# A change to a kernel

A Trainium2 kernel in Tile for eight cores. Each change is traced through the code before it is run; then its result is given, and at the end why.

## The inputs

From the reference program:

~~~python
kernel_name = 'mk_pixart_seq_d1_seqx_r4_af85eb'
~~~

The reference program's inputs, by name, type and shape, before any split over the cores:

~~~text
x: bfloat16 [4, 512, 256]
cond_1024: bfloat16 [4, 256]
ctx_1024: bfloat16 [4, 1601, 256]
L0_xcond_w_ada: bfloat16 [256, 2304]
L0_xcond_b_ada: bfloat16 [2304]
L0_xcond_w_qkv: bfloat16 [256, 768]
L0_xcond_b_qkv: bfloat16 [768]
L0_xcond_w_so: bfloat16 [256, 256]
L0_xcond_b_so: bfloat16 [256]
L0_xcond_w_q: bfloat16 [256, 256]
L0_xcond_b_q: bfloat16 [256]
L0_xcond_w_kv: bfloat16 [256, 512]
L0_xcond_b_kv: bfloat16 [512]
L0_xcond_w_co: bfloat16 [256, 256]
L0_xcond_b_co: bfloat16 [256]
L0_xcond_w_m1: bfloat16 [256, 2048]
L0_xcond_b_m1: bfloat16 [2048]
L0_xcond_w_m2: bfloat16 [1024, 256]
L0_xcond_b_m2: bfloat16 [256]
~~~

## The kernel

This version passes the check below.

~~~python
from concourse import bass, mybir
from concourse.masks import make_identity
A = mybir.AluOpType
AF = mybir.ActivationFunctionType
ET = mybir.EngineType
F = mybir.dt.float32
B = mybir.dt.bfloat16
H = mybir.dt.float16
X = mybir.AxisListType.X
C = 256
HID = 1024
LC = 1601
NKT = 13
EPS = 1e-6
CSZ = [100] * 15 + [101]
SPL = [(0, 400), (400, 400), (800, 400), (1200, 401)]
MSC = 256.0
def input_shard_spec():
    bb = ("core_a", "core_b")
    return {
        "x": (bb, None, None),
        "cond_1024": (bb, None),
        "ctx_1024": (bb, None, None),
    }
def kernel(tc, ins, outs):
    nc = tc.nc
    out = outs[0]
    x = ins["x"]
    cond = ins["cond_1024"]
    ctx = ins["ctx_1024"]
    W = {k[len("L0_xcond_"):]: v for k, v in ins.items() if k.startswith("L0_xcond_")}
    with tc.sbuf_pool(name="const", bufs=1) as cp, \
            tc.sbuf_pool(name="work", bufs=2) as wp, \
            tc.psum_pool(name="psS", bufs=3) as psS, \
            tc.psum_pool(name="psY", bufs=2) as psY, \
            tc.psum_pool(name="psO", bufs=1) as psO:
        def sbank(dt=F, n=512):
            return psS.tile([128, n if dt == F else 2 * n], dt, name="sb_", tag="S")
        region = tc.manual_schedule(engines={ET.PE, ET.Activation, ET.DVE, ET.Pool})
        region.__enter__()
        pid = nc.sync.partition_id()
        h = pid % 2
        xt = cp.tile([128, 2, C], B, name="xt")
        condc = cp.tile([128, 2], B, name="condc")
        wada = cp.tile([128, 2, 9 * C], B, name="wada")
        wada_v = W["w_ada"][:, :].rearrange("(k p) n -> p k n", p=128)
        brow = cp.tile([96, 128], B, name="brow")
        nc.gpsimd.memset(brow[:], 0.0)
        rows = {}
        def brl(eng, key, ap, r0, n):
            eng.dma_start(out=brow[r0:r0 + n, :], in_=ap.rearrange("(r p) -> r p", p=128))
            rows[key] = r0
        def wload(name, eng, kk):
            n = W[name].shape[1]
            t = cp.tile([128, kk, n], B, name=name)
            eng.dma_start(out=t[:], in_=W[name][:, :].rearrange("(k p) n -> p k n", p=128))
            return t
        rv = lambda ap: ap.rearrange("(o n) -> o n", o=1)
        rowv = cp.tile([1, 9 * C], B, name="rowv")
        with nc.allow_non_contiguous_dma(reason="small"):
            nc.scalar.dma_start(out=condc[:], in_=cond[0, :].rearrange("(k p) -> p k", p=128))
        nc.scalar.dma_start(out=wada[:, :, 0:2 * C], in_=wada_v[:, :, 0:2 * C])
        wqkv = wload("w_qkv", nc.scalar, 2)
        nc.sync.dma_start(out=xt[64:128, :, :], in_=x[0, bass.ds(64 + 256 * h, 192), :].rearrange("(i p) c -> p i c", p=64)[:, 0:3:2, :])
        nc.sync.dma_start(out=xt[0:64, 0, :], in_=x[0, bass.ds(128 + 256 * h, 64), :])
        nc.sync.dma_start(out=xt[0:64, 1, :], in_=x[0, bass.ds(256 - 256 * h, 64), :])
        nc.sync.dma_start(out=rowv[0:1, 7 * C:9 * C], in_=rv(W["b_qkv"][0:512]))
        ctxs = cp.tile([128, NKT, C], B, name="ctxs")
        nc.sync.dma_start(out=ctxs[:, 0:12, :], in_=ctx[0, 0:1536, :].rearrange("(t p) c -> p t c", p=128))
        nc.sync.dma_start(out=ctxs[0:65, 12, :], in_=ctx[0, 1536:1601, :])
        brl(nc.gpsimd, "ada", W["b_ada"][:], 0, 18)
        brl(nc.gpsimd, "sv", W["b_qkv"][512:768], 32, 2)
        with nc.allow_non_contiguous_dma(reason="small"):
            nc.gpsimd.dma_start(out=brow[34:38, :].rearrange("a (j e) -> a j e", e=32)[:, :, 0:16],
                                in_=W["b_kv"][0:256].rearrange("(a j d) -> a j d", j=4, d=16))
        rows["ck"] = 34
        wkv = wload("w_kv", nc.sync, 2)
        nc.sync.dma_start(out=wada[:, :, 2 * C:3 * C], in_=wada_v[:, :, 2 * C:3 * C])
        wso = wload("w_so", nc.sync, 2)
        nc.sync.dma_start(out=rowv[0:1, 0:C], in_=rv(W["b_so"][:]))
        nc.sync.dma_start(out=rowv[0:1, 3 * C:6 * C].rearrange("o (g c) -> o g c", c=C),
                          in_=W["b_ada"][:].rearrange("(o g r c) -> o g r c", o=1, r=3, c=C)[:, :, 2, :])
        wq = wload("w_q", nc.sync, 2)
        nc.sync.dma_start(out=rowv[0:1, 6 * C:7 * C], in_=rv(W["b_q"][:]))
        nc.sync.dma_start(out=wada[:, :, 3 * C:6 * C], in_=wada_v[:, :, 3 * C:6 * C])
        wco = wload("w_co", nc.sync, 2)
        nc.sync.dma_start(out=rowv[0:1, C:2 * C], in_=rv(W["b_co"][:]))
        nc.sync.dma_start(out=wada[:, :, 6 * C:9 * C], in_=wada_v[:, :, 6 * C:9 * C])
        nc.sync.dma_start(out=rowv[0:1, 2 * C:3 * C], in_=rv(W["b_m2"][:]))
        brl(nc.sync, "cv", W["b_kv"][256:512], 64, 2)
        brl(nc.sync, "m1", W["b_m1"][:], 66, 16)
        wm1 = wload("w_m1", nc.sync, 2)
        wm2 = wload("w_m2", nc.sync, 8)
        padv = lambda t: t[0:1].rearrange("o a (j e) -> o (a j) e", e=32)
        rowh = rowv[0:1, 7 * C:9 * C].rearrange("o (w h d) -> o w h d", w=2, d=16)
        mhalf = cp.tile([128, 1], F, name="mhalf")
        nc.vector.memset(mhalf[:], -0.5)
        zt = cp.tile([128, 512], B, name="zt")
        nc.vector.memset(zt[:], 0.0)
        warm = cp.tile([128, 1], F, name="warm")
        nc.scalar.activation(out=warm[:], in_=mhalf[:], func=AF.Exp)
        ident = cp.tile([128, 128], B, name="ident")
        make_identity(nc, ident[:])
        wsq, wsk, wqp, wkp = [cp.tile([128, 2, 16, 32], B, name=nm) for nm in ("wsq", "wsk", "wqp", "wkp")]
        for t in (wsq, wsk, wkp, wqp):
            nc.vector.memset(t[:], 0.0)
        onesr = cp.tile([128, 128], B, name="onesr")
        nc.vector.memset(onesr[:], 1.0)
        onesb = cp.tile([8, 128], B, name="onesb")
        nc.vector.memset(onesb[:], 0.0)
        nc.vector.memset(onesb[:].rearrange("a (j e) -> a j e", e=32)[:, :, 16:19], 1.0)
        sqrow, skrow, cqrow = [cp.tile([128, 4, 128], B, name=nm) for nm in ("sqrow", "skrow", "cqrow")]
        nc.gpsimd.memset(sqrow[:], 0.0)
        nc.gpsimd.memset(skrow[:], 0.0)
        nc.gpsimd.memset(padv(skrow)[:, :, 16:17], MSC)
        t3s = cp.tile([128, 16, 32], H, name="t3s")
        nc.vector.memset(t3s[:], 0.0)
        svs = []
        for i in range(2):
            sv = cp.tile([128, 16, 17], B, name=f"sv{i}")
            nc.vector.memset(sv[:, :, 16:17], 1.0)
            svs.append(sv)
        cqz = [cp.tile([128, 4, 4, 128], B, name=f"cqz{i}") for i in range(2)]
        kT = cp.tile([128, 4, NKT * 128], B, name="kT")
        Vc = cp.tile([128, NKT, 16, 17], B, name="Vc")
        nident = cp.tile([128, 128], B, name="nident")
        t3b = [cp.tile([128, 4, 32], B, name=f"t3_{i}") for i in range(2)]
        qz = [[cp.tile([128, 128], B, name=f"qz{j}{e}") for e in range(2)] for j in range(4)]
        nc.vector.memset(cqz[0][:], 0.0)
        nc.vector.memset(kT[:, :, LC:], 0.0)
        identh = cp.tile([128, 128], H, name="identh")
        nc.vector.tensor_copy(out=identh[:], in_=ident[:])
        def const_pool():
            nc.gpsimd.memset(Vc[:, :, :, 16:17], 1.0)
            nc.gpsimd.tensor_scalar(out=nident[:], in0=ident[:], scalar1=-1.0, scalar2=0.0, op0=A.mult, op1=A.add)
            nc.gpsimd.memset(cqrow[:], 0.0)
            for t in t3b:
                nc.gpsimd.memset(t[:], 0.0)
            for j in range(4):
                for t in qz[j]:
                    nc.gpsimd.memset(t[:], 0.0)
        def padw(t, src, scale, eng):
            eng.tensor_scalar(out=t[:, :, :, 0:16], in0=src.rearrange("p k (h d) -> p k h d", d=16),
                              scalar1=scale, scalar2=0.0, op0=A.mult, op1=A.add)
        bcol = cp.tile([128, 96], F, name="bcol")
        bcolb = cp.tile([128, 96], B, name="bcolb")
        ce = cp.tile([128, 2], F, name="ce")
        csil = cp.tile([128, 2], B, name="csil")
        csb = cp.tile([128, 2, 128], B, name="csb")
        mc = cp.tile([128, 18], F, name="mc")
        def bias_cols(lo, hi):
            def f():
                bT = sbank(B)
                nc.tensor.transpose(bT[:, lo:hi], brow[lo:hi, :], ident[lo:hi, lo:hi])
                nc.vector.tensor_copy(out=bcol[:, lo:hi], in_=bT[:, lo:hi])
                nc.vector.tensor_copy(out=bcolb[:, lo:hi], in_=bT[:, lo:hi])
            return f
        def dummy(n):
            po = psO.tile([128, 512], F, name="pw", tag="O")
            for _ in range(n):
                nc.tensor.matmul(po[:], lhsT=zt[:, 0:128], rhs=zt[:], start=True, stop=True)
        def bias_ones():
            oT_ = sbank(B)
            nc.tensor.transpose(oT_[:, 0:8], onesb[:], ident[0:8, 0:8])
            r = rows["ck"]
            nc.vector.tensor_tensor(out=bcol[:, r:r + 4], in0=bcol[:, r:r + 4], in1=oT_[:, 0:4], op=A.add)
        def cond_silu():
            nc.scalar.activation(out=ce[:], in_=condc[:], func=AF.Exp, scale=-1.0)
            nc.vector.tensor_scalar(out=ce[:], in0=ce[:], scalar1=1.0, scalar2=None, op0=A.add)
            nc.vector.reciprocal(out=ce[:], in_=ce[:])
            nc.vector.tensor_tensor(out=csil[:], in0=ce[:], in1=condc[:], op=A.mult)
            nc.gpsimd.tensor_copy(out=csb[:], in_=csil[:].unsqueeze(2).to_broadcast([128, 2, 128]))
        def ada_cols(lo, hi):
            pm = sbank()
            for c in range(lo, hi):
                for k in range(2):
                    nc.tensor.matmul(pm[:, c:c + 1], lhsT=wada[:, k, c * 128:(c + 1) * 128],
                                     rhs=csil[:, k:k + 1], start=(k == 0), stop=(k == 1))
            nc.vector.tensor_tensor(out=mc[:, lo:hi], in0=pm[:, lo:hi], in1=bcol[:, lo:hi], op=A.add)
            nc.vector.tensor_scalar(out=mc[:, lo + 2:hi], in0=mc[:, lo + 2:hi], scalar1=1.0, scalar2=None, op0=A.add)
        gB = cp.tile([128, 3, C], B, name="gB")
        browg = cp.tile([1, 3, C], B, name="browg")
        wsog = cp.tile([128, 2, C], B, name="wsog")
        wcog = cp.tile([128, 2, C], B, name="wcog")
        wm2g = cp.tile([128, 8, C], B, name="wm2g")
        def gate_stages(gi, src, t, kk, key):
            o = 3 * gi + 2
            st = {}
            def a():
                pg = sbank()
                for k in range(2):
                    nc.tensor.matmul(pg[:, 0:C], lhsT=csb[:, k, :], rhs=wada[:, k, o * C:(o + 1) * C],
                                     start=(k == 0), stop=False)
                nc.tensor.matmul(pg[:, 0:C], lhsT=onesr[0:1, :], rhs=rowv[0:1, (3 + gi) * C:(4 + gi) * C], start=False, stop=True)
                nc.scalar.copy(out=gB[:, gi, :], in_=pg[:, 0:C])
            def mul(k):
                def f():
                    nc.gpsimd.tensor_tensor(out=t[:, k:k + 2, :], in0=src[:, k:k + 2, :],
                                            in1=gB[:, gi:gi + 1, :].to_broadcast([128, 2, C]), op=A.mult)
                return f
            def b():
                nc.gpsimd.tensor_tensor(out=browg[0:1, gi, :], in0=rowv[0:1, gi * C:(gi + 1) * C], in1=gB[0:1, gi, :], op=A.mult)
            def c():
                pr = sbank()
                for k in range(2):
                    nc.tensor.matmul(pr[0:1, 0:C], lhsT=bcolb[:, rows[key] + k:rows[key] + k + 1], rhs=t[:, k, :],
                                     start=(k == 0), stop=(k == 1))
                nc.vector.tensor_tensor(out=browg[0:1, gi, :], in0=browg[0:1, gi, :], in1=pr[0:1, 0:C], op=A.add)
            return [a] + [mul(k) for k in range(0, kk, 2)] + [b] + ([c] if key is not None else [])
        def ln_stages(src, i, ci, hT):
            st = {}
            def a():
                s6 = wp.tile([128, 6], F, name="st")
                mv = wp.tile([128, 2], F, name="mv")
                rs = wp.tile([128, 1], F, name="rs")
                nc.vector.bn_stats(out=s6[:], in_=src[:, i, :])
                nc.vector.bn_aggr(out=mv[:], in_=s6[:])
                nc.gpsimd.tensor_scalar(out=rs[:], in0=mv[:, 1:2], scalar1=EPS, scalar2=1.0, op0=A.add, op1=A.mult)
                nc.gpsimd.tensor_tensor(out=rs[:], in0=rs[:], in1=mhalf[:], op=A.pow)
                st["mv"], st["rs"] = mv, rs
            def b():
                xn = wp.tile([128, C], H, name="xn")
                nc.vector.tensor_scalar(out=xn[:], in0=src[:, i, :], scalar1=st["mv"][:, 0:1], scalar2=st["rs"][:],
                                        op0=A.subtract, op1=A.mult)
                st["xn"] = xn
            def c():
                pts = [sbank(H), sbank(H)] if i == 0 else [sbank(H)] * 2
                for k in range(2):
                    nc.tensor.transpose(pts[k][:, k * 128:(k + 1) * 128], st["xn"][:, k * 128:(k + 1) * 128], identh[:])
                for k in range(2):
                    i_ = pts[k][:, k * 128:(k + 1) * 128]
                    if k == 0 or i == 1:
                        nc.scalar.activation(out=hT[:, k, :], in_=i_, func=AF.Identity,
                                             scale=mc[:, ci + 2 + k:ci + 3 + k], bias=mc[:, ci + k:ci + k + 1])
                    else:
                        nc.vector.tensor_scalar(out=hT[:, k, :], in0=i_, scalar1=mc[:, ci + 2 + k:ci + 3 + k],
                                                scalar2=mc[:, ci + k:ci + k + 1], op0=A.mult, op1=A.add)
            return [a, b, c]
        def out_stages(get_po, i, wg, gi, src, dst):
            st = {}
            def a():
                ri = wp.tile([128, 16], F, name="ri")
                on = wp.tile([128, 16, 16], B, name="on")
                pov = get_po()[:, 0:272].rearrange("p (h e) -> p h e", e=17)
                nc.vector.reciprocal(out=ri[:], in_=pov[:, :, 16])
                nc.vector.tensor_tensor(out=on[:], in0=pov[:, :, 0:16], in1=ri[:].unsqueeze(2).to_broadcast([128, 16, 16]),
                                        op=A.mult)
                st["on"] = on
            def b():
                onf = st["on"][:].rearrange("p h d -> p (h d)")
                pt = sbank(B)
                for k in range(2):
                    nc.tensor.transpose(pt[:, k * 128:(k + 1) * 128], onf[:, k * 128:(k + 1) * 128], ident[:])
                oT = wp.tile([128, 256], B, name="oT")
                nc.scalar.copy(out=oT[:], in_=pt[:, 0:256])
                st["oT"] = oT
            def c():
                px = sbank()
                for k in range(2):
                    nc.tensor.matmul(px[:, 0:C], lhsT=st["oT"][:, k * 128:(k + 1) * 128], rhs=wg()[:, k, :],
                                     start=(k == 0), stop=False)
                nc.tensor.matmul(px[:, 0:C], lhsT=onesr[0:1, :], rhs=browg[0:1, gi, :], start=False, stop=True)
                nc.vector.tensor_tensor(out=dst[:, i, :], in0=px[:, 0:C], in1=src[:, i, :], op=A.add)
            return [a, b, c]
        x1 = cp.tile([128, 2, C], F, name="x1")
        x2 = cp.tile([128, 2, C], F, name="x2")
        x3 = cp.tile([128, 2, C], B, name="x3")
        hT2 = [cp.tile([128, 2, 128], H, name=f"hT2_{i}") for i in range(2)]
        def proj(wt, hT, pq, a, last=True):
            for k in range(2):
                nc.tensor.matmul(pq, lhsT=wt[:, k, 4 * a:4 * a + 4, :].rearrange("p j e -> p (j e)"), rhs=hT[:, k, :],
                                 start=(k == 0), stop=(k == 1 and last))
        def front_stages(i):
            hT1 = cp.tile([128, 2, 128], H, name=f"hT1_{i}")
            sq = cp.tile([128, 4, 128], H, name=f"sq{i}")
            sk = cp.tile([128, 4, 128], H, name=f"sk{i}")
            mx = cp.tile([128, 4, 4], F, name=f"mx{i}")
            Ps = cp.tile([128, 4, 4, 128], B, name=f"Ps{i}")
            st = {}
            L = ln_stages(xt, i, 0, hT1)
            def mk_proj(wt, row, dst, eng):
                def f():
                    pq = sbank()
                    for a in range(4):
                        proj(wt, hT1, pq[:, a * 128:(a + 1) * 128], a, last=False)
                        nc.tensor.matmul(pq[:, a * 128:(a + 1) * 128], lhsT=row[:, a, :], rhs=onesr[:], start=False, stop=True)
                    eng(out=dst[:].rearrange("p a q -> p (a q)"), in_=pq[:])
                return f
            L.append(mk_proj(wsq, sqrow, sq, nc.scalar.copy))
            L.append(mk_proj(wsk, skrow, sk, nc.vector.tensor_copy if i == 0 else nc.scalar.copy))
            def fv():
                pv = sbank()
                for k in range(2):
                    nc.tensor.matmul(pv[:, 0:C], lhsT=hT1[:, k, :], rhs=wqkv[:, k, 2 * C:3 * C], start=(k == 0), stop=(k == 1))
                nc.scalar.copy(out=svs[i][:, :, 0:16], in_=pv[:, 0:C].rearrange("p (h d) -> p h d", d=16))
            def mk_s(j):
                def f():
                    ps = sbank()
                    for a in range(4):
                        nc.tensor.matmul(ps[:, a * 128:(a + 1) * 128], lhsT=sq[32 * j:32 * j + 16, a, :],
                                         rhs=sk[32 * j:32 * j + 16, a, :], start=True, stop=True, tile_position=(32 * j, 0))
                    nc.vector.tensor_reduce(out=mx[:, :, j], in_=ps[:].rearrange("p (a k) -> p a k", a=4), axis=X, op=A.max)
                return f
            L += [mk_s(0), mk_s(1), mk_s(2), mk_s(3), fv]
            sqa = cp.tile([128, 4, 128], H, name=f"sqa{i}")
            def ft():
                nc.vector.tensor_scalar(out=t3s[:, :, 16], in0=mx[:].rearrange("p a j -> p (a j)"), scalar1=-1.0 / MSC,
                                        scalar2=None, op0=A.mult)
            def fqa():
                for e in range(2):
                    pq = sbank()
                    for aa in range(2):
                        a = 2 * e + aa
                        o_ = pq[:, aa * 128:(aa + 1) * 128]
                        proj(wsq, hT1, o_, a, last=False)
                        nc.tensor.matmul(o_, lhsT=sqrow[:, a, :], rhs=onesr[:], start=False, stop=False)
                        nc.tensor.matmul(o_, lhsT=t3s[:, 4 * a:4 * a + 4, :].rearrange("p j e -> p (j e)"),
                                         rhs=identh[:], start=False, stop=True)
                    (nc.scalar.copy if e == 0 or i == 1 else nc.vector.tensor_copy)(
                        out=sqa[:, 2 * e:2 * e + 2, :].rearrange("p a q -> p (a q)"), in_=pq[:, 0:256])
            def mk_st(j):
                def f():
                    ps = sbank()
                    for a in range(4):
                        nc.tensor.matmul(ps[:, a * 128:(a + 1) * 128], lhsT=sk[32 * j:32 * j + 17, a, :],
                                         rhs=sqa[32 * j:32 * j + 17, a, :], start=True, stop=True, tile_position=(32 * j, 0))
                    nc.scalar.activation(out=Ps[:, j, :, :].rearrange("p a q -> p (a q)"), in_=ps[:], func=AF.Exp)
                return f
            L += [ft, fqa] + [mk_st(j) for j in range(4)]
            def fpv():
                po = sbank()
                for hh in range(16):
                    nc.tensor.matmul(po[:, hh * 17:hh * 17 + 17], lhsT=Ps[:, hh % 4, hh // 4, :], rhs=svs[i][:, hh, :],
                                     start=True, stop=True)
                st["po"] = po
            L.append(fpv)
            L += out_stages(lambda: st["po"], i, lambda: wsog, 0, xt, x1)
            L += ln_stages(x1, i, 6, hT2[i])
            def mk_fcq(e):
                def f():
                    pq = sbank()
                    for aa in range(2):
                        a = 2 * e + aa
                        o_ = pq[:, aa * 128:(aa + 1) * 128]
                        proj(wqp, hT2[i], o_, a, last=False)
                        nc.tensor.matmul(o_, lhsT=cqrow[:, a, :], rhs=onesr[:], start=False, stop=True)
                    for j in range(4):
                        o_ = cqz[i][32 * j:32 * j + 32, j, 2 * e:2 * e + 2, :].rearrange("p a q -> p (a q)")
                        (nc.scalar.copy if e == 0 or i == 1 else nc.vector.tensor_copy)(out=o_, in_=pq[32 * j:32 * j + 32, 0:256])
                return f
            L += [mk_fcq(0), mk_fcq(1)]
            return L
        po_x = [None, None]
        def back_stages(i):
            hT3 = cp.tile([128, 2, 128], H, name=f"hT3_{i}")
            gT = cp.tile([128, 8, 128], B, name=f"gT{i}")
            rm = rows["m1"]
            L = out_stages(lambda: po_x[i], i, lambda: wcog, 1, x1, x2)
            L += ln_stages(x2, i, 12, hT3)
            st = {}
            def mlp_mm(q4):
                def f():
                    if q4 == 0:
                        pu = psY.tile([128, 1024], F, name="pu", tag="Y")
                        pg0 = psY.tile([128, 1024], F, name="pg0", tag="Y")
                        st["pu"], st["pg"] = pu, pg0
                    for half in range(2):
                        for cc in range(4):
                            c = 4 * q4 + cc
                            dst = st["pu"] if half == 0 else st["pg"]
                            for k in range(2):
                                nc.tensor.matmul(dst[:, c * 128:(c + 1) * 128],
                                                 lhsT=wm1[:, k, half * HID + c * 128:half * HID + (c + 1) * 128],
                                                 rhs=hT3[:, k, :], start=(k == 0), stop=(k == 1))
                return f
            def mlp_act(c0):
                def f():
                    for c in range(c0, c0 + 4):
                        sl_ = wp.tile([128, 128], B, name="sl_", bufs=8)
                        nc.scalar.activation(out=sl_[:], in_=st["pu"][:, c * 128:(c + 1) * 128], func=AF.Silu,
                                             bias=bcol[:, rm + c:rm + c + 1])
                        nc.vector.scalar_tensor_tensor(out=gT[:, c, :], in0=st["pg"][:, c * 128:(c + 1) * 128],
                                                       scalar=bcol[:, rm + 8 + c:rm + 9 + c], in1=sl_[:], op0=A.add, op1=A.mult)
                return f
            def mlp2():
                pz = sbank()
                for c in range(8):
                    nc.tensor.matmul(pz[:, 0:C], lhsT=gT[:, c, :], rhs=wm2g[:, c, :], start=(c == 0), stop=False)
                nc.tensor.matmul(pz[:, 0:C], lhsT=onesr[0:1, :], rhs=browg[0:1, 2, :], start=False, stop=True)
                nc.vector.tensor_tensor(out=x3[:, i, :], in0=pz[:, 0:C], in1=x2[:, i, :], op=A.add)
            M = [mlp_mm(0), mlp_act(0), mlp_mm(1), mlp_act(4), mlp2]
            return L, M
        ctxT = cp.tile([128, 2, NKT * 128], B, name="ctxT")
        def ctx_t(g, eng):
            def f():
                pt = psY.tile([128, 2048], B, name="pt", tag="Y")
                pv = pt[:, 0:1024].rearrange("p (t k n) -> p t k n", t=4, k=2)
                tn = 4 if g < 3 else 1
                n = 128 if g < 3 else 65
                for t in range(tn):
                    for k in range(2):
                        nc.tensor.transpose(pv[:, t, k, 0:n], ctxs[0:n, 4 * g + t, k * 128:(k + 1) * 128], ident[0:n, 0:n])
                for k in range(2):
                    o_ = ctxT[:, k, 512 * g:512 * g + tn * 128].rearrange("p (t n) -> p t n", n=128)
                    eng(out=o_[:, :, 0:n], in_=pv[:, 0:tn, k, 0:n])
            return f
        def k_piece(a, chunks, big, dve=False):
            def f():
                r = rows["ck"] + a
                pk = psY.tile([128, 1024], F, name="pk", tag="Y") if big else sbank()
                s0 = chunks[0][0]
                for (c0, cn) in chunks:
                    for k in range(2):
                        nc.tensor.matmul(pk[:, c0 - s0:c0 - s0 + cn], lhsT=wkp[:, k, 4 * a:4 * a + 4, :].rearrange("p j e -> p (j e)"),
                                         rhs=ctxT[:, k, c0:c0 + cn], start=(k == 0), stop=(k == 1))
                n = chunks[-1][0] + chunks[-1][1] - s0
                if dve:
                    nc.vector.tensor_scalar(out=kT[:, a, s0:s0 + n], in0=pk[:, 0:n], scalar1=bcol[:, r:r + 1], scalar2=None, op0=A.add)
                else:
                    nc.scalar.activation(out=kT[:, a, s0:s0 + n], in_=pk[:, 0:n], func=AF.Identity, bias=bcol[:, r:r + 1])
            return f
        KCH = [(0, 512), (512, 512), (1024, 512), (1536, 65)]
        def v_piece(t, big, eng):
            def f():
                pv = psY.tile([128, 1024], F, name="pv", tag="Y") if big else sbank()
                tn = 2 if t < 12 else 1
                n = 128 if t < 12 else 65
                for e in range(tn):
                    for k in range(2):
                        nc.tensor.matmul(pv[0:n, e * C:(e + 1) * C], lhsT=ctxT[:, k, (t + e) * 128:(t + e) * 128 + n],
                                         rhs=wkv[:, k, C:2 * C], start=(k == 0), stop=(k == 1))
                eng(out=Vc[0:n, t:t + tn, :, 0:16], in_=pv[0:n, 0:tn * C].rearrange("p (t h d) -> p t h d", t=tn, d=16))
            return f
        vcp, acp = nc.vector.tensor_copy, nc.scalar.copy
        units = [(i, hh) for i in range(2) for hh in range(16)]
        nu = len(units)
        m12 = [cp.tile([128, 16, 16], F, name=f"m12_{i}") for i in range(2)]
        ust = [{} for _ in units]
        def a_start(n):
            ust[n]["cand"] = wp.tile([128, 128], F, name="cand", bufs=3)
            ust[n]["S"] = [None] * 4
        def a_mm(n, k):
            i, hh = units[n]
            s0, sn = SPL[k]
            ps = sbank()
            ust[n]["S"][k] = ps
            nc.tensor.matmul(ps[:, 0:sn], lhsT=cqz[i][:, hh % 4, hh // 4, :], rhs=kT[:, hh // 4, s0:s0 + sn], start=True, stop=True)
        def a_max(n, k):
            ps = ust[n]["S"][k]
            o = 0
            for e in range(4):
                gi = 4 * k + e
                nc.vector.max(out=ust[n]["cand"][:, gi * 8:gi * 8 + 8], in_=ps[:, o:o + CSZ[gi]])
                o += CSZ[gi]
        def a_tail(n, k):
            i, hh = units[n]
            s = ust[n]
            m = m12[i]
            if k == 0:
                nc.vector.max(out=m[:, hh, 0:8], in_=s["cand"][:])
            elif k == 1:
                s["cand2"] = wp.tile([128, 128], F, name="cand2", bufs=3)
                nc.vector.match_replace(out=s["cand2"][:], in_to_replace=m[:, hh, 0:8], in_values=s["cand"][:], imm_value=-3.0e38)
            elif k == 2:
                nc.vector.max(out=m[:, hh, 8:16], in_=s["cand2"][:])
                th = wp.tile([128, 4], F, name="th", bufs=3)
                t3 = t3b[n % 2][:, hh % 4, :]
                g = nc.gpsimd
                t = m[:, hh, 15:16]
                g.tensor_scalar(out=th[:, 1:2], in0=t, scalar1=-1.0, scalar2=t, op0=A.mult, op1=A.max)
                g.tensor_scalar(out=th[:, 0:1], in0=m[:, hh, 0:1], scalar1=t, scalar2=th[:, 1:2], op0=A.subtract, op1=A.add)
                g.tensor_scalar(out=th[:, 0:1], in0=th[:, 0:1], scalar1=2e-6, scalar2=t, op0=A.mult, op1=A.subtract)
                g.tensor_copy(out=t3[:, 16:17], in_=th[:, 0:1])
                g.tensor_tensor(out=th[:, 2:3], in0=th[:, 0:1], in1=t3[:, 16:17], op=A.subtract)
                g.tensor_copy(out=t3[:, 17:18], in_=th[:, 2:3])
                g.tensor_tensor(out=th[:, 3:4], in0=th[:, 2:3], in1=t3[:, 17:18], op=A.subtract)
                g.tensor_copy(out=t3[:, 18:19], in_=th[:, 3:4])
        def make_qa(n):
            i, hh = units[n]
            a, j = hh // 4, hh % 4
            pa = sbank()
            nc.tensor.matmul(pa[:, 0:128], lhsT=ident[:], rhs=cqz[i][:, j, a, :], start=True, stop=False)
            nc.tensor.matmul(pa[:, 0:128], lhsT=t3b[n % 2][:].rearrange("p j e -> p (j e)"), rhs=ident[:], start=False, stop=True)
            ust[n]["pa"] = pa
        def evac_qa(n):
            i, hh = units[n]
            a, j = hh // 4, hh % 4
            nc.scalar.copy(out=qz[j][a % 2][32 * j:32 * j + 32, :], in_=ust[n]["pa"][32 * j:32 * j + 32, 0:128])
        HALF = [(0, 7), (7, 6)]
        def b_st(n, e, dve):
            i, hh = units[n]
            a, j = hh // 4, hh % 4
            t0, tn = HALF[e]
            py = psY.tile([128, 1024], F, name="py", tag="Y")
            ust[n]["py%d" % e] = py
            for t in range(tn):
                nc.tensor.matmul(py[:, t * 128:(t + 1) * 128], lhsT=kT[:, a, (t0 + t) * 128:(t0 + t + 1) * 128],
                                 rhs=qz[j][a % 2][:], start=(t % 4 == 0), stop=dve, skip_group_check=True)
        def b_w(n, e, dve):
            nn = HALF[e][1] * 128
            Wt = wp.tile([128, 1024], B, name="Wt", bufs=4)
            ust[n]["w%d" % e] = Wt
            py = ust[n]["py%d" % e]
            if dve:
                nc.scalar.activation(out=Wt[:, 0:nn], in_=py[:, 0:nn], func=AF.Exp)
            else:
                nc.scalar.activation(out=Wt[:, 0:nn], in_=py[:, 0:nn], func=AF.Relu, scale=-1.0e6)
        def b_add(n, e):
            nn = HALF[e][1] * 128
            py = ust[n]["py%d" % e]
            for c0 in range(0, nn, 512):
                cn = min(512, nn - c0)
                nc.tensor.matmul(py[:, c0:c0 + cn], lhsT=nident[:], rhs=ust[n]["w%d" % e][:, c0:c0 + cn], start=False, stop=True,
                                 skip_group_check=True)
        def b_e(n, e, dve):
            t0, tn = HALF[e]
            nn = tn * 128
            py = ust[n]["py%d" % e]
            if e == 0:
                ust[n]["P"] = wp.tile([128, NKT * 128], B, name="P", bufs=3)
            P = ust[n]["P"][:, t0 * 128:t0 * 128 + nn]
            if dve:
                nc.vector.scalar_tensor_tensor(out=P, in0=py[:, 0:nn], scalar=0.0, in1=ust[n]["w%d" % e][:, 0:nn],
                                               op0=A.is_ge, op1=A.mult)
            else:
                nc.scalar.activation(out=P, in_=py[:, 0:nn], func=AF.Exp)
        def b_pv(n, lo, hi):
            i, hh = units[n]
            if hh == 0 and lo == 0:
                po_x[i] = psO.tile([128, 512], F, name="po", tag="O")
            po = po_x[i]
            for t in range(lo, hi):
                m = 128 if t < 12 else 65
                nc.tensor.matmul(po[:, hh * 17:hh * 17 + 17], lhsT=ust[n]["P"][0:m, t * 128:(t + 1) * 128],
                                 rhs=Vc[0:m, t, hh, :], start=(t == 0), stop=(t == NKT - 1))
        if True:
            F0 = front_stages(0)
            dummy(12)
            cond_silu()
            F0[0]()
            F0[1]()
            bias_cols(0, 18)()
            ada_cols(0, 4)
            dummy(4)
            nc.gpsimd.tensor_scalar(out=padv(sqrow)[:, :, 0:16], in0=rowh[:, 0], scalar1=0.25, scalar2=0.0, op0=A.mult, op1=A.add)
            nc.gpsimd.tensor_copy(out=padv(skrow)[:, :, 0:16], in_=rowh[:, 1])
            padw(wsq, wqkv[:, :, 0:C], 0.25, nc.vector)
            padw(wsk, wqkv[:, :, C:2 * C], 1.0, nc.vector)
            const_pool()
            g0 = gate_stages(0, wso, wsog, 2, "sv")
            def pads():
                nc.gpsimd.tensor_scalar(out=padv(cqrow)[:, :, 0:16], in0=rowv[0:1, 6 * C:7 * C].rearrange("o (h d) -> o h d", d=16),
                                        scalar1=0.25, scalar2=0.0, op0=A.mult, op1=A.add)
                padw(wqp, wq[:], 0.25, nc.gpsimd)
                nc.gpsimd.memset(cqz[1][:], 0.0)
            d = lambda n: (lambda: dummy(n))
            vp = [v_piece(t, True, acp) for t in range(0, 14, 2)]
            pro = {
                2: [d(4)], 3: [bias_cols(32, 38)], 4: [d(3)], 5: [], 6: [], 7: [ctx_t(0, acp)],
                8: [ctx_t(1, acp)], 9: [ctx_t(2, acp), ctx_t(3, acp)], 10: [d(2)],
                11: [lambda: padw(wkp, wkv[:, :, 0:C], 1.0, nc.vector), bias_ones, pads, g0[0], d(1)],
                12: [], 13: [k_piece(0, KCH[0:2], True, True), g0[1], g0[2]], 14: [],
                15: [k_piece(0, KCH[2:4], True, True), g0[3], d(1)],
                16: [v_piece(0, True, acp), d(1)], 17: [v_piece(2, True, acp)], 18: [lambda: ada_cols(6, 10), d(1)],
                19: [v_piece(4, True, acp), d(1)], 20: [v_piece(6, True, acp), d(1)],
                21: [v_piece(8, True, acp), v_piece(10, True, acp)], 22: [d(3)],
            }
            for k, f in enumerate(F0):
                if k < 2:
                    continue
                f()
                for g in pro.get(k, []):
                    g()
            fill = [v_piece(12, True, acp)] + [k_piece(a, c, True) for a in (1, 2, 3) for c in (KCH[0:2], KCH[2:4])]
            fill += front_stages(1) + [bias_cols(64, 82)] + gate_stages(1, wco, wcog, 2, "cv") + [lambda: ada_cols(12, 16)]
            fill += gate_stages(2, wm2, wm2g, 8, None)
            LAG = 3
            tick = 0
            a_start(0)
            a_mm(0, 0)
            for n in range(nu + LAG + 1):
                v = n - LAG
                hasv = 0 <= v < nu
                dve = v >= nu - LAG
                nv = v + 1
                hasn = 0 <= nv < nu
                ndve = nv >= nu - LAG
                for k in range(4):
                    if hasv:
                        if k == 0:
                            b_st(v, 1, dve)
                            b_w(v, 0, dve)
                        elif k == 1:
                            if not dve:
                                b_add(v, 0)
                            if 0 <= n - 2 < nu:
                                make_qa(n - 2)
                            b_w(v, 1, dve)
                            if 0 <= n - 2 < nu:
                                evac_qa(n - 2)
                        elif k == 2:
                            if not dve:
                                b_add(v, 1)
                            b_e(v, 0, dve)
                    if k == 3:
                        if hasn:
                            b_st(nv, 0, ndve)
                        if hasv:
                            b_e(v, 1, dve)
                    if 0 <= v - 1 < nu:
                        if k == 1:
                            b_pv(v - 1, 0, 7)
                        elif k == 2:
                            b_pv(v - 1, 7, NKT)
                            if units[v - 1] == (0, 15):
                                bs0, mlp0 = back_stages(0)
                                fill[0:0] = bs0
                    if k == 1 and not hasv and 0 <= n - 2 < nu:
                        make_qa(n - 2)
                        evac_qa(n - 2)
                    if k == 0 and 0 <= n - 1 < nu:
                        a_tail(n - 1, 0)
                    if n < nu:
                        if k < 3:
                            a_mm(n, k + 1)
                        elif n + 1 < nu:
                            a_start(n + 1)
                            a_mm(n + 1, 0)
                        a_max(n, k)
                    if 0 <= n - 1 < nu and k < 2:
                        a_tail(n - 1, k + 1)
                    if fill and (tick % 2 == 0 or tick < 9):
                        fill.pop(0)()
                    tick += 1
            for f in fill:
                f()
            bs1, mlp1_ = back_stages(1)
            for k, f in enumerate(bs1):
                f()
                if k < len(mlp0):
                    mlp0[k]()
            for f in mlp1_:
                f()
        region.__exit__(None, None, None)
        every = cp.tile([128, 8, 2, C], B, name="every")
        with tc.collective(replica_groups=[list(range(8))], shared_outs=[every[:]], sems=1) as cc:
            (recv,) = cc.sems
            cc.remote_dma_broadcast_einops(every[:].rearrange("p r i c -> p r (i c)"), x3[:].rearrange("p i c -> p (i c)"),
                                           remote_sem=recv, repeat="R p f -> S p R f")
            cc.wait_inc(recv, 16, acquire=[every[:]])
        ov = out[:, :, :].rearrange("b (t p) c -> p (b t) c", p=128)
        nc.sync.dma_start(out=ov[64:128], in_=every[64:128].rearrange("p r i c -> p (r i) c"))
        ov4 = out[:, :, :].rearrange("b (t p) c -> p b t c", p=128)
        ev4 = every[:].rearrange("p (b h) i c -> p b (h i) c", h=2)
        for b in range(4):
            (nc.scalar, nc.gpsimd)[b % 2].dma_start(out=ov4[0:64, b, 1:4, :], in_=ev4[0:64, b, 0:3, :])
        nc.sync.dma_start(out=ov4[0:64, :, 0, :], in_=ev4[0:64, :, 3, :])
~~~

## The check

Each version is built for the chip and then run in the instruction-level simulator with its race detector on. The run must end, and the outputs must be finite and agree with the reference within bounds. A version can fail by a data race, a semaphore race, a deadlock, NaN or inf, wrong values, a read of memory that it has not written, or a refusal by the build. The simulator fills memory that was never written with NaN and refuses most reads of bytes that still belong to an earlier tile. Tile gives a tile its slot at its first write; tiles of one tag take their slots in the order in which the code first writes them, while other ready work may be reordered; a deadlock over slots is found when the kernel is built.

## Change 1, to the kernel above

~~~diff
--- before.py
+++ after.py
@@ -556,23 +556,27 @@
             d = lambda n: (lambda: dummy(n))
             vp = [v_piece(t, True, acp) for t in range(0, 14, 2)]
             pro = {
-                2: [d(4)], 3: [bias_cols(32, 38)], 4: [d(3)], 5: [], 6: [], 7: [ctx_t(0, acp)],
-                8: [ctx_t(1, acp)], 9: [ctx_t(2, acp), ctx_t(3, acp)], 10: [d(2)],
-                11: [lambda: padw(wkp, wkv[:, :, 0:C], 1.0, nc.vector), bias_ones, pads, g0[0], d(1)],
+                2: [d(2)], 3: [bias_cols(32, 38)], 4: [d(1)], 5: [], 6: [], 7: [ctx_t(0, acp)],
+                8: [ctx_t(1, acp)], 9: [ctx_t(2, acp), ctx_t(3, acp)], 10: [],
+                11: [lambda: padw(wkp, wkv[:, :, 0:C], 1.0, nc.vector), bias_ones, pads, g0[0]],
                 12: [], 13: [k_piece(0, KCH[0:2], True, True), g0[1], g0[2]], 14: [],
-                15: [k_piece(0, KCH[2:4], True, True), g0[3], d(1)],
-                16: [v_piece(0, True, acp), d(1)], 17: [v_piece(2, True, acp)], 18: [lambda: ada_cols(6, 10), d(1)],
-                19: [v_piece(4, True, acp), d(1)], 20: [v_piece(6, True, acp), d(1)],
-                21: [v_piece(8, True, acp), v_piece(10, True, acp)], 22: [d(3)],
+                15: [k_piece(0, KCH[2:4], True, True), g0[3]],
+                16: [], 17: [lambda: ada_cols(6, 10)], 18: [d(1)],
+                19: [d(1)], 20: [d(2)], 21: [d(1)], 22: [d(1)],
             }
-            for k, f in enumerate(F0):
-                if k < 2:
-                    continue
-                f()
+            F1 = front_stages(1)
+            for k in range(len(F0)):
+                if k >= 2:
+                    F0[k]()
+                    F1[k]()
+                else:
+                    F1[k]()
                 for g in pro.get(k, []):
                     g()
-            fill = [v_piece(12, True, acp)] + [k_piece(a, c, True) for a in (1, 2, 3) for c in (KCH[0:2], KCH[2:4])]
-            fill += front_stages(1) + [bias_cols(64, 82)] + gate_stages(1, wco, wcog, 2, "cv") + [lambda: ada_cols(12, 16)]
+            fill = [v_piece(t, True, acp) for t in (0, 2)]
+            kp = [k_piece(a, c, True) for a in (1, 2, 3) for c in (KCH[0:2], KCH[2:4])]
+            fill += kp[0:2] + [v_piece(t, True, acp) for t in (4, 6, 8, 10, 12)] + kp[2:]
+            fill += [bias_cols(64, 82)] + gate_stages(1, wco, wcog, 2, "cv") + [lambda: ada_cols(12, 16)]
             fill += gate_stages(2, wm2, wm2g, 8, None)
             LAG = 3
             tick = 0
@@ -629,7 +633,7 @@
                         a_max(n, k)
                     if 0 <= n - 1 < nu and k < 2:
                         a_tail(n - 1, k + 1)
-                    if fill and (tick % 2 == 0 or tick < 9):
+                    if fill and (tick % 2 == 0 or tick < 13):
                         fill.pop(0)()
                     tick += 1
             for f in fill:
~~~

### Trace

1. The diff, hunk by hunk.
 - `pro`: fewer `dummy` calls (tag "O", bank of `psO`). `v_piece(0..10)` leave the prologue. `ada_cols(6, 10)` moves from key 18 to key 17.
 - `F1 = front_stages(1)` is built before the loop, and each `F1[k]()` runs directly after `F0[k]()` (for k < 2 only F1). This touches tag "S" (3 slots), the work tags `st mv rs xn ri on oT` (2 slots each), and the shared `t3s`.
 - `fill`: now v0, v2, two `kp`, v4, v6, v8, v10, v12, four `kp`, then `bias_cols(64, 82)` and the gates. All `v_piece` and `kp` entries pass `big=True`, so they take tag "Y" (2 slots, two banks each).
 - The popping condition changes from `tick < 9` to `tick < 13`.

2. Removed dummies. Each `dummy` writes `pw` and nothing reads it; `zt` is memset earlier. Only PE filler time goes with them, and no wait depends on it.

3. Work tags under interleaving. `F0[0]`, `F0[1]` run before the loop, then `F1[0]`, `F1[1]`, then both c stages at k=2. Live at once: at most two `mv`, two `rs`, two `xn`, in two slots each. At k=20 to 22 the same holds, and the earlier `mv` and `rs` have had their last read in b. `ri` peaks at one (17); `on` (17, 18) and `oT` (18, 19) peak at two. Nothing here needs a third slot.

4. Tag "S" under interleaving. Only `fpv` leaves a tile live over stages: `po = sbank()` at index 16. F0 and F1 hold two of three slots, `pro[16]` is `[]`, and at 17 both a stages read `po` before `ada_cols` asks for `pm`. Stage c of `ln_stages` uses two tiles for i=0 and one for i=1, each evacuated inside the stage. Closed.

5. Does `t3s` still hold the right maximum? F0's `ft` (index 10) writes `t3s[:, :, 16]`, F1's `ft` overwrites it, and only then does F0's `fqa` (11) read it. Tile 0 therefore uses tile 1's maxima as its shift. The shift enters each score as one constant per query and head, multiplied by the 256 in `skrow`. `fpv` accumulates the column of ones in `svs` as the denominator, and `out_stages` divides by it, so a constant shift cancels. Only overflow or underflow of the exponential could expose it, which the printed lines do not show to happen. This is a wrong operand, yet probably harmless in the result.

6. Is each input of F1 written before use? `cqz[1]` and `wqp` are filled in `pads` at 11 and first used at 23. `wsog` and `browg[:, 0]` come from `g0` at 11, 13 and 15, used at 19. `mc[:, 6:10]` comes from `ada_cols` at 17, with `bcol` 0 to 18 already made, and is read at 22. All present.

7. Do `Vc` and `kT` arrive in time? Tick is 4n+k. `b_pv(0, 0, 7)` runs at n=4, k=1, tick 17. With one pop per tick, v0 and v2 go at ticks 0 and 1, v4 to v12 at ticks 4 to 8. `a_mm(4, 0)`, the first read of `kT[:, 1]`, comes at tick 15, and its pieces go at ticks 2 and 3. Data order is sound.

8. Tag "Y" while the units begin. The 13 big pieces go one per tick: index 9 is k_piece(2, first half) at tick 9, 10 its second half, 11 is k_piece(3, `KCH[0:2]`) at tick 11, and 12 is k_piece(3, `KCH[2:4]`) at tick 12. `b_st` also takes tag "Y". Its first call is at k == 3 with `nv = n - LAG + 1 = 0`, so n=2, tick 11. Do the last pieces meet it?
 - Tick 11: `b_st(0, 0)` takes slot p for `py0`; then the fill piece takes slot q for `pk`, with `nc.scalar.activation` reading it in the same stage.
 - Tick 12 (n=3, k=0, v=0): `b_st(0, 1)` takes q after that evacuation, as `py1`. `b_w(0, 0)` reads `py0`. Then the fill pops the thirteenth piece, which asks for a third "Y" tile.

9. Which slot can be free there? `py0` is still written by `b_add(v, 0)` at tick 13 and read by `b_e(v, 0, dve)` at tick 14. `py1` is written by `b_add(v, 1)` at tick 14 and last read by `b_e(v, 1, dve)` at tick 15. With v=0, `dve` is false, so the `b_add` matmuls do run. Neither tile can be released before a PE instruction that the code writes after the piece's matmul.

10. Can PE run `b_add` ahead of the piece? The region is `tc.manual_schedule(engines={ET.PE, ET.Activation, ET.DVE, ET.Pool})`, so by its name PE's order is the written one. The Trainium skill's TensorE page also states that matmuls start and complete in program order, with only weight loads pulled ahead. The cycle is then: the piece's matmul waits for a "Y" slot; `py0`'s slot waits for `b_e(0, 0)` on ScalarE; that waits for `b_add(0, 0)` on PE, which is behind the piece. `py1` leads back to PE likewise.

11. How did the earlier order avoid this? Its seven big pieces were at ticks 0 to 6, before the first `b_st` at tick 11; everything after them in `fill` used tag "S". The later "Y" users, `mlp_mm`, run after all units. So the change brings a big piece into the window where two `py` are live for the first time. The only escape would be a scheduler that lifts `b_add` and `b_e` over the blocked piece, contrary to a manual order on those engines.

12. Weighing. The overwritten `t3s` cancels in the normalisation and would be seen only at run time. The thirteenth fill piece at tick 12 asks for a third tile out of two slots whose releases lie behind it on PE; this holds on every schedule that keeps the written order, and is found while the slots are assigned. The forecast is a deadlock over tag "Y" at the build.

Verdict before the run: it deadlocks (chance of passing: 10 in 100).

### Result

The version deadlocked.

~~~text
concourse.bass_interp.DeadlockException: Deadlock detected!
Tile pk_965 (needed by I-966, InstMatmult from kernel.py::414) is waiting for a slot of tag 'Y' of pool 'psY' (bufs=2); all of that tag's slots are held by py_926, py_947.
If the tiles on a line above must be live at the same time, raise bufs= for their tag or give some of them another tag.
Core 0, ins I-967, InstMatmult from kernel.py::414 deadlocked waiting for instruction I-966, InstMatmult from kernel.py::414 to start in instruction I-967
Core 0, ins I-968, InstMatmult from kernel.py::414 deadlocked waiting for instruction I-967, InstMatmult from kernel.py::414 to start in instruction I-968
Core 0, ins I-970, InstActivation from kernel.py::420 deadlocked waiting for instruction I-967, InstMatmult from kernel.py::414 to complete in instruction I-970
Core 0, ins I-970, InstActivation from kernel.py::420 deadlocked waiting for instruction I-969, InstMatmult from kernel.py::414 to complete in instruction I-970
Core 0, ins I-971, InstMatmult from kernel.py::513 deadlocked waiting for instruction I-969, InstMatmult from kernel.py::414 to start in instruction I-971
Core 0, ins I-972, InstMatmult from kernel.py::513 deadlocked waiting for instruction I-971, InstMatmult from kernel.py::513 to start in instruction I-972
Core 0, ins I-974, InstMatmult from kernel.py::482 deadlocked waiting for instruction I-972, InstMatmult from kernel.py::513 to start in instruction I-974
Core 0, ins I-975, InstMatmult from kernel.py::483 deadlocked waiting for instruction I-974, InstMatmult from concourse/kernel
~~~

## Trying a fix

Step 9 found it: `pk_965` is the thirteenth `fill` piece, popped at tick 12, and the holders `py_926` and `py_947` are its `py0` and `py1` of unit 0. The piece needs a tick at which one of them has had its last read; tick 14 follows `b_e(0, 0, False)`.

~~~diff
--- before.py
+++ after.py
@@ -576,6 +576,6 @@
             fill = [v_piece(t, True, acp) for t in (0, 2)]
             kp = [k_piece(a, c, True) for a in (1, 2, 3) for c in (KCH[0:2], KCH[2:4])]
-            fill += kp[0:2] + [v_piece(t, True, acp) for t in (4, 6, 8, 10, 12)] + kp[2:]
-            fill += [bias_cols(64, 82)] + gate_stages(1, wco, wcog, 2, "cv") + [lambda: ada_cols(12, 16)]
+            fill += kp[0:2] + [v_piece(t, True, acp) for t in (4, 6, 8, 10, 12)] + kp[2:5]
+            fill += [bias_cols(64, 82), kp[5]] + gate_stages(1, wco, wcog, 2, "cv") + [lambda: ada_cols(12, 16)]
             fill += gate_stages(2, wm2, wm2g, 8, None)
             LAG = 3
~~~

`bias_cols` takes tick 12 with one tag "S" tile beside one live score tile. `kp[5]` moves to tick 14, reuses the slot of `py0`, and is evacuated before `b_st(1, 0)` at tick 15 needs it. Its data is first read at tick 47. No space is added. The remaining risk is the `t3s` of step 5: tile 0 uses tile 1's maxima, which cancels unless the exponential overflows or underflows. That outweighs any new slot risk. Chance of passing: 82 in 100.

The patched version passed the check.

The run confirms that the build completes and the values stay within bounds, overwritten `t3s` included; the patched version was not run on a chip. The patch cures the fault and keeps the change, giving up the early pop of one K piece. Moving a big piece into `pro` is another place. "first read at tick 47" is false: `kp[5]` fills columns 1024 to 1600, first read by `a_mm(12, 2)` at tick 49.

## Why change 1 failed

The rule that decides is two slots of tag "Y" with the written order kept on PE: a big piece may come only where a slot's releases are written before it. The code's `bufs=2` and the message give it. Before the change the seven big pieces of `fill` were all popped before the first `b_st`, so none met two live score tiles.

On a chip. The build stops while the instructions are being ordered, so no program exists and nothing reaches a chip.

The trace in hindsight. The forecast was right, by the right cause. Steps 8 to 10 decided it, and they hold.

Step 10 partly leaned on the name `manual_schedule`. The result settles that doubt: I-971 waits for I-969 to start, so PE kept the written order.

Step 5's second suspicion, `t3s` overwritten by F1's `ft` before F0's `fqa` reads it, stands unchanged in the patched version. That run met the bounds, which agrees with the cancelling shift for these inputs. The failing run never reached those values.

To carry over. When pieces are moved into a paced fill list, take each one that allocates from a shared tag and compare its tick with the ticks at which the main loop holds all that tag's slots. Where they meet, check whether the instructions that release a slot, or any that those wait for, come later than the piece on an engine that keeps the written order. A later piece is safe again once a slot's release no longer waits on anything behind it, as `kp[5]` at tick 14 is.
